# A change to a kernel

A Trainium2 kernel in raw Bass. Each change is traced through the code before it is run; then its result is given, and at the end why.

## The inputs

From the reference program:

~~~python
kernel_name = 'mk_adj_preln_d4_adj_r2_2770e9'
~~~

The reference program's inputs, by name, type and shape:

~~~text
x: float32 [16, 512, 128]
adj: float32 [512, 512]
L0_gnn_alpha_train: float32 [512]
L0_gnn_w: float32 [128, 128]
L0_gnn_d: float32 [128]
L0_gnn_fc_in_w: float32 [128, 128]
L0_gnn_fc_in_b: float32 [128]
L1_gnn_W1: float32 [128, 128]
L1_gnn_b1: float32 [128]
L1_gnn_W2: float32 [128, 128]
L1_gnn_b2: float32 [128]
L2_gnn_W1: float32 [256, 128]
L2_gnn_b1: float32 [256]
L2_gnn_g1: float32 [256]
L2_gnn_be1: float32 [256]
L2_gnn_W2: float32 [128, 256]
L2_gnn_b2: float32 [128]
L2_gnn_g2: float32 [128]
L2_gnn_be2: float32 [128]
L3_gnn_Wg0: float32 [128, 128]
L3_gnn_bg0: float32 [128]
L3_gnn_Wg1: float32 [128, 128]
L3_gnn_bg1: float32 [128]
L3_gnn_Wih: float32 [4, 512, 128]
L3_gnn_Whh: float32 [4, 512, 128]
L3_gnn_bih: float32 [4, 512]
L3_gnn_bhh: float32 [4, 512]
~~~

## The kernel

This version passes the check below. Parts that the changes do not touch are left out, as marked.

~~~python
from contextlib import ExitStack, contextmanager
import numpy as np
import concourse.bass as bass
from concourse import mybir
F32 = mybir.dt.float32
U32 = mybir.dt.uint32
ALU = mybir.AluOpType
ACT = mybir.ActivationFunctionType
AX = mybir.AxisListType
ds = bass.ds
P = 128
NB = 16
N = 512
KB = N // P
D = 128
# ... lines 16 to 20 left out
NEWTON = 8
BIG = 1e30
FAR = -10.0
TOL = 8.0 * 2.0 ** -24
# ... lines 25 to 52 stand in the diff
    return (0, 2, 3) if k == 0 else (0, 2, 1, 3)
def gates_upto(k):
    return 0 if k == 0 else 4 * k - 1
def gates_before(p):
    return sum(NB // nbt // 2 * gates_upto(q) for q, nbt, _ in LSTM_PLAN if q < p)
def parts_before(p):
    return sum(NB // nbt // 2 * 4 * (q - 1) for q, nbt, _ in LSTM_PLAN if q < p)
# ... lines 60 to 68 left out
def _pack(name, n):
    COLS[name] = (sum(c for _, c in COLS.values()), n)
# ... lines 71 to 73 left out
NCOLS = sum(c for _, c in COLS.values())
class Chain:
    def __init__(self, eng, sem):
        self.eng, self.sem, self.n = eng, sem, 0
    def go(self, ins):
        ins.then_inc(self.sem, 1)
        self.n += 1
# ... lines 81 to 86 stand in the diff
    def restart(self):
        self.wait()
        self.eng.sem_clear(self.sem)
        self.n = 0
    @contextmanager
    def loop(self, count):
        self.restart()
        with self.eng.Fori(0, count) as i:
            yield i
            self.restart()
def build(nc, t, out):
    with ExitStack() as ctx:
        def sb(name, shape, dt=F32):
            return ctx.enter_context(nc.sbuf_tensor(name, shape, dt))
        def sem(name):
            return ctx.enter_context(nc.semaphore(name))
        X = sb("X", [P, NB, KB, D])
# ... lines 104 to 107 left out
        WK = sb("WK", [P, 2 * KB, N])
        A = WK[:, 0:KB, :]
        below = WK[:, KB:2 * KB, :]
        adjT = sb("adjT", [P, KB, N])
        ahT = sb("ahT", [P, KB, N])
        eye = sb("eye", [P, KB, N + 1])
        LT = sb("LT", [P, KB, N])
        V = sb("V", [P, KB, N])
# ... lines 116 to 118 left out
        ones = sb("ones", [P, P])
# ... lines 120 to 126 left out
        sm = sb("sm", [P, 64, 4])
        stat = sb("stat", [P, 2, NB, 6])
        lnst = sb("lnst", [P, NB * KB, 6])
        lnmv = sb("lnmv", [P, NB * KB, 2])
# ... lines 131 to 143 stand in the diff
        erow = sb("erow", [P, N + 1])
        srow = sb("srow", [P, N + 1])
        rsrow = sb("rsrow", [P, N])
        bn = sb("bn", [P, 16])
        ps = ctx.enter_context(nc.psum_tensor("ps", [P, 8, 512], F32))
        Hf = H[:, :, :, :].rearrange("p b k d -> p (b k d)")
        def big(base, k):
            return base[:, k * KB * N:(k + 1) * KB * N].rearrange("p (k n) -> p k n", k=KB)
        DO, RR, TT, LE = (big(Hf, k) for k in range(4))
# ... lines 153 to 161 stand in the diff
        def lstm_buf(k, n):
            return Hf[:, k * N:(k + n) * N].rearrange("p (s n) -> p s n", s=n)
        gates = [lstm_buf(0, 4), lstm_buf(4, 4)]
        cell, ctanh, hid, ig = (lstm_buf(8 + 2 * k, 2) for k in range(4))
        B0 = A.rearrange("p k (b d) -> p (k b d)", d=D).rearrange("p (b k d) -> p b k d", b=4, k=KB)
# ... lines 167 to 170 left out
        def r_row(k):
            return (urow, qrow)[k // 4][0:1, (k % 4) * D:(k % 4 + 1) * D]
# ... lines 173 to 177 left out
        ident = same[:, 0, :]
        WihT = V[:, :, :]
        WhhT = QT[:, :, :]
        names = ("loaded", "lstm_loaded", "stored", "dchain", "achain", "pchain",
                 "ones_ready",
                 "pre_row", "pre_sqrt_in", "pre_sqrt_out", "pre_diag", "pre_row2",
# ... lines 184 to 193 stand in the diff
                 "wy_ps", "wy_sb", "w_ps", "w_sb", "back_ps", "back_done", "ut_ps", "ut_sb",
                 "agg_ps", "agg_sb", "h1_ps", "h1_sb", "o_ps", "o_sb", "l1_ps", "l1_done",
                 "c_agg_ps", "c_agg_sb", "c_y_ps", "c_y_seen", "bn1_in", "bn1_out",
# ... lines 197 to 202 left out
        S = {n: sem(n) for n in names}
        gate_ps = [sem(f"gate_ps{s}") for s in range(2)]
        gate_sb = [sem(f"gate_sb{s}") for s in range(2)]
        cell_ready = [sem(f"cell_ready{s}") for s in range(2)]
        cell_tanh = [sem(f"cell_tanh{s}") for s in range(2)]
        hid_ready = [sem(f"hid_ready{s}") for s in range(2)]
# ... lines 209 to 225 left out
        LOADS = 12
        block = ctx.enter_context(nc.Block())
        @block.sync
        def _(sp):
            for dst, src in ((A, t["adj"]), (adjT[:], t["adjT"]), (eye[:], t["eye"]), (below, t["below"]),
                             (cols[:], t["cols"]), (wts[:, 0:11, :], t["wts"]), (rows[:], t["rows"]),
                             (same[:], t["same"]), (middle[:], t["middle"])):
                sp.dma_start(dst, src).then_inc(S["loaded"], 16)
            for q in range(3):
                a, b = (0, 6, 11, 16)[q], (0, 6, 11, 16)[q + 1]
                sp.dma_start(X[:, a:b], t["x"][:, a:b]).then_inc(S["loaded"], 16)
# ... lines 237 to 239 left out
            for b in range(0, NB, 4):
                sp.wait_ge(S["out_ready"], b + 4)
                sp.dma_start(out[:, b:b + 4], X[:, b:b + 4]).then_inc(S["stored"], 16)
            sp.wait_ge(S["stored"], 16 * 4)
        @block.tensor
        def _(pe):
            mm = nc.tensor.matmul
            def turn(dst, src):
                return nc.tensor.transpose(dst, src, ident)
            pe.wait_ge(S["loaded"], 16 * LOADS)
# ... lines 250 to 253 left out
            for k in range(2):
                pe.wait_ge(S["pre_diag"], k + 1)
                mm(ps[:, 1 + k, :], ones[:], (qrow, urow)[k][:], start=True, stop=True).then_inc(S["pre_row2"], 1)
            pe.wait_ge(S["pre_diag"], 3)
            mm(ps[:, 3, :], ones[:], qrow[:], start=True, stop=True).then_inc(S["pre_row2"], 1)
            pe.wait_ge(S["m2_in"], 1)
            mm(ps[:, 4, 0:D], W["wT"], urow[:, 0:D], start=True, stop=True).then_inc(S["m2_ps"], 1)
# ... lines 261 to 294 left out
            def euler_tile(t):
# ... lines 296 to 301 left out
                if k is None:
                    pe.wait_ge(S["x0_ready"], 4 * g + j + 1)
                    for nb in range(KB):
                        m = turn(ps[:, bank, nb * P:(nb + 1) * P], B0[:, j, nb, :])
# ... lines 306 to 308 left out
                if k < EULER:
                    for mb in range(KB):
                        mm(ps[:, bank, :], LT[:, mb, j * P:(j + 1) * P], state(k + 1)[:, :, mb, :],
                           start=(mb == 0), stop=False, skip_group_check=True)
                if k == 0:
                    mm(ps[:, bank, :], ident, w_of[EULER % 2][:, j, :].unsqueeze(1).broadcast_to([P, 4, D]),
                       start=False, stop=False, skip_group_check=True)
                for q in range(4):
                    m = mm(ps[:, bank, q * D:(q + 1) * D], x0T[:, q, j * P:(j + 1) * P],
# ... lines 318 to 379 stand in the diff
                    mm(ps[:, c, :], ones[:], DG_[:, c, :], start=True, stop=True).then_inc(S["row_ready"], 1)
                if lv == 0:
                    for u in range(EULER):
# ... lines 383 to 430 left out
            for q in reversed(range(KB)):
# ... lines 432 to 442 left out
                mm(ps[:, 5, :], MM[:, 3, c], urow[:], start=True, stop=True).then_inc(S["w_ps"], 1)
# ... lines 444 to 543 left out
            for p, nbt, nw in LSTM_PLAN:
                turns = NB // nbt // 2
                M = nbt * nw
# ... lines 547 to 549 left out
                for i in range(turns):
                    for k in range(p):
                        n = i * p + (base + k)
                        done = i * gates_upto(p) + (gates_before(p) + gates_upto(k))
                        for s in range(2):
                            if done > 0:
                                pe.wait_ge(gate_sb[s], done)
# ... lines 557 to 567 left out
            with pe.Fori(0, NB // 2) as i:
                for s in range(2):
                    pe.wait_ge(S["st4"], 2 * i + s + 1)
                    for nb in range(KB):
                        m = turn(ps[:, 4 * s, nb * P:(nb + 1) * P], HS[:, s, nb * P:(nb + 1) * P])
# ... lines 573 to 575 left out
        def _(pool):
            def stage(staged, used):
                with pool.Fori(0, NB // 2) as i:
                    for s in range(2):
                        nc.gpsimd.tensor_copy(HS[:, s, :].rearrange("p (k d) -> p k d", k=KB),
                                              H[:, ds(i * 2 + s, 1), :, :].rearrange("p o k d -> p (o k) d"))\
                            .then_inc(staged, 1)
                    pool.wait_ge(used, i * 2 + 2)
# ... lines 584 to 601 stand in the diff
                for nb in range(KB):
                    pool.wait_ge(S["eu_sb"], (g + 1) * TILES - KB + nb + 1)
                    xb = X[:, 4 * g:4 * g + 4, nb, :]
                    g_.tensor_tensor(xb, xb, B1[:, :, nb, :], ALU.add).then_inc(S["x_added"], 1)
# ... lines 606 to 620 left out
        def _(act):
            fn = nc.scalar.activation
            def ln_root(k):
                act.wait_ge(S["ln_in"], 2 * k + 1)
                fn(lnc[:, 1, :], lnc[:, 0, :], ACT.Sqrt).then_inc(S["ln_root"], 1)
            def ln(k):
                ln_root(k)
                act.wait_ge(S["ln_in"], 2 * k + 2)
                for b in range(NB):
                    for nb in range(KB):
                        c = b * KB + nb
                        m = fn(H[:, b, nb, :], X[:, b, nb, :], ACT.Relu, bias=lnc[:, 3, c:c + 1],
                               scale=lnc[:, 2, c:c + 1])
                    m.then_inc(S["ln_out"], 1)
            act.wait_ge(S["loaded"], 16 * LOADS)
            fn(al[:], wcol["alpha"], ACT.Sigmoid).then_inc(S["alpha_sig"], 1)
            act.wait_ge(S["pre_sqrt_in"], 1)
            fn(sm[:, 2:4, :], sm[:, 0:2, :], ACT.Sqrt).then_inc(S["pre_sqrt_out"], 1)
            ln_root(0)
            def table_fill():
# ... lines 641 to 643 left out
                fn(ST[:, 0, D:D + 1], wcol["fcb"], ACT.Copy).then_inc(S["table_sb"], 1)
# ... lines 645 to 650 left out
            def table_out():
# ... lines 652 to 654 left out
                fn(qrow[0:1, :], ps[0:1, 7, :], ACT.Copy).then_inc(S["table_sb"], 1)
            def w_evict(u):
                act.wait_ge(S["w_tile_ps"], u + 1)
                fn(w_of[u % 2], ps[:, 4 + u % 2, :].rearrange("p (k d) -> p k d", k=KB), ACT.Copy).then_inc(S["w_tile_sb"], 1)
            def euler_input(g):
                if g == 0:
                    act.wait_ge(S["ln_in"], 2)
                for q in range(4):
                    for nb in range(KB):
                        c = (4 * g + q) * KB + nb
                        m = fn(B0[:, q, nb, :], X[:, 4 * g + q, nb, :], ACT.Relu, bias=lnc[:, 3, c:c + 1],
                               scale=lnc[:, 2, c:c + 1])
                    m.then_inc(S["x0_ready"], 1)
            def euler_evict(t):
# ... lines 669 to 672 left out
                if k is None:
                    fn(x0T[:, j, :], ps[:, 4 + t % 4, :], ACT.Copy).then_inc(S["eu_sb"], 1)
                    return
                if k == EULER and j == 0 and g > 0:
# ... lines 677 to 707 stand in the diff
                for i in range(NEWTON):
                    act.wait_ge(S["disc_ready"], lv * (NEWTON + 1) + i + 1)
                    fn(small("root"), small("disc"), ACT.Sqrt).then_inc(S["sqrt_ready"], 1)
# ... lines 711 to 724 left out
                fn(small("root"), small("disc"), ACT.Sqrt).then_inc(S["sqrt_ready"], 1)
                act.wait_ge(S["vt_ps"], lv + 1)
                fn(TT[:, :, 0:w], ps[:, 0:4, 0:w], ACT.Copy).then_inc(S["vt_sb"], 1)
# ... lines 728 to 736 left out
            fn(U[:, :, :], ps[:, 0:4, :], ACT.Copy).then_inc(S["z_ready"], 1)
            act.wait_ge(S["x_added"], 4 * KB)
            with act.Fori(0, LOCAL) as l:
                act.wait_ge(S["y_ps"], l + 1)
                fn(XT_[:, 0:2, :], ps[:, 5:7, :], ACT.Copy).then_inc(S["y_sb"], 1)
            for n in range(KB):
                act.wait_ge(S["vtr_ps"], n + 1)
                fn(VTs, ps[:, 7, :], ACT.Copy).then_inc(S["vtr_sb"], 1)
                act.wait_ge(S["wy_ps"], n + 1)
                fn(urow[:], ps[:, 4, :], ACT.Copy).then_inc(S["wy_sb"], 1)
                act.wait_ge(S["w_ps"], n + 1)
                fn(qrow[:], ps[:, 5, :], ACT.Copy).then_inc(S["w_sb"], 1)
            act.wait_ge(S["ut_ps"], 1)
            fn(UT[:, :, :], ps[:, 0:4, :], ACT.Copy).then_inc(S["ut_sb"], 1)
            ln(1)
            with act.Fori(0, NB // 2) as i:
                for s in range(2):
                    act.wait_ge(S["agg_ps"], i * 2 + s + 1)
                    fn(AG[:, s, :], ps[:, 4 * s, :], ACT.Copy).then_inc(S["agg_sb"], 1)
                for s in range(2):
                    act.wait_ge(S["h1_ps"], i * 2 + s + 1)
                    fn(HR[:, s, :], ps[:, 4 * s + 1, :], ACT.Relu, bias=wcol["b1"]).then_inc(S["h1_sb"], 1)
# ... lines 759 to 765 left out
            fn(bn[:, 4:6], bn[:, 2:4], ACT.Sqrt).then_inc(S["bn1_root"], 1)
            act.wait_ge(S["bn1_in"], 2)
            with act.Fori(0, NB // 2) as i:
                for s in range(2):
                    act.wait_ge(S["d_y_ps"], i * 2 + s + 1)
                    for h in range(2):
                        fn(RL[:, 2 * s + h, :], ps[:, 4 * s + h, :], ACT.Relu, bias=bn[:, 8 + h:9 + h],
                           scale=bn[:, 6 + h:7 + h]).then_inc(S["d_r_sb"], 1)
            act.wait_ge(S["bn2_in"], 1)
            fn(bn[:, 2:3], bn[:, 1:2], ACT.Sqrt).then_inc(S["bn2_root"], 1)
            act.wait_ge(S["bn2_in"], 2)
            with act.Fori(0, NB // 2) as i:
                for s in range(2):
                    fn(RL[:, s, :], H[:, ds(i * 2 + s, 1), :, :].rearrange("p o k d -> p (o k d)"), ACT.Identity,
                       bias=bn[:, 5:6], scale=bn[:, 4:5]).then_inc(S["e_sb"], 1)
                act.wait_ge(S["e_ps"], i * 2 + 2)
            ln(3)
            with act.Fori(0, NB // 2) as i:
                for s in range(2):
                    act.wait_ge(S["g_agg_ps"], i * 2 + s + 1)
                    fn(RL[:, s, :], ps[:, 4 * s, :], ACT.Copy).then_inc(S["g_agg_sb"], 1)
# ... lines 787 to 789 left out
                for s in range(2):
                    act.wait_ge(S["g_agg2_ps"], i * 2 + s + 1)
                    fn(RL[:, 2 + s, :], ps[:, 4 * s + 2, :], ACT.Copy).then_inc(S["g_agg2_sb"], 1)
# ... lines 793 to 798 left out
            for p, nbt, nw in LSTM_PLAN:
                turns, M = NB // nbt // 2, nbt * nw
                for i in range(turns):
                    for k in range(p):
                        n = i * p + (base + k)
                        done = i * gates_upto(p) + (gates_before(p) + gates_upto(k))
                        for s in range(2):
                            for j, q in enumerate(gate_order(k)):
                                act.wait_ge(gate_ps[s], done + (j + 1))
                                if k == 0 and q == 3:
                                    act.wait_ge(hid_ready[s], n)
                                fn(gates[s][:, q, 0:M], ps[:, 4 * s + q, 0:M], ACT.Tanh if q == 2 else ACT.Sigmoid,
                                   bias=lbias[:, 4 * (p - 1) + q:4 * (p - 1) + q + 1]).then_inc(gate_sb[s], 1)
# ... lines 812 to 815 left out
        def _(dve):
            v = nc.vector
            ch = Chain(dve, S["dchain"])
            go, step = ch.go, ch.step
            tt, ts_, stt = v.tensor_tensor, v.tensor_scalar, v.scalar_tensor_tensor
            def ttr(out, a, b, acc, scale=1.0, init=0.0):
                return v.tensor_tensor_reduce(out=out, in0=a, in1=b, scale=scale, scalar=init, op0=ALU.mult,
                                              op1=ALU.add, accum_out=acc)
            def ln(k):
                for c in range(NB * KB):
                    go(v.bn_stats(lnst[:, c, :], X[:, c // KB, c % KB, :]))
                ch.wait()
                for c in range(NB * KB):
                    go(v.bn_aggr(lnmv[:, c, :], lnst[:, c, :]))
                ch.wait()
# ... lines 831 to 833 left out
                stt(lnc[:, 3, :], lnmv[:, :, 0], -1.0, lnc[:, 2, :], ALU.mult, ALU.mult).then_inc(S["ln_in"], 1)
# ... lines 835 to 840 left out
            v.memset(ones[:], 1.0).then_inc(S["ones_ready"], 1)
            dve.wait_ge(S["loaded"], 16 * LOADS)
# ... lines 843 to 846 left out
            ch.wait()
# ... lines 848 to 863 left out
            diagonal(qrow, dinv).then_inc(S["pre_diag"], 1)
            diagonal(urow, dinv2).then_inc(S["pre_diag"], 1)
# ... lines 866 to 869 left out
            ch.wait()
# ... lines 871 to 882 left out
            diagonal(qrow, al[:]).then_inc(S["pre_diag"], 1)
# ... lines 884 to 887 left out
            step(ts_(xcol[:, 0:1], wcol["d"], 0.0, 1.0, ALU.max, ALU.min))
            ts_(urow[:, 0:D], W["wT"], xcol[:, 0:1], None, ALU.mult).then_inc(S["m2_in"], 1)
            dve.wait_ge(S["m2_ps"], 1)
            step(ts_(W["M2"], ident, 1.0 - DT, None, ALU.mult))
            step(stt(W["M2"], ps[:, 4, 0:D], DT, W["M2"], ALU.mult, ALU.add))
            dve.wait_ge(S["pre_row"], 1)
            v.tensor_copy(rsrow[:], ps[:, 0, :]).then_inc(S["lt_ready"], 1)
            tt(lbias[:], wcol["bih"], wcol["bhh"], ALU.add).then_inc(S["lstm_bias"], 1)
            ln(0)
# ... lines 897 to 984 stand in the diff
            for b in range(KB):
                go(v.tensor_copy(QT[:, b, b * P:(b + 1) * P], ident))
            ch.wait()
            go(ts_(srow[:, 1:N], erow_s[:, 0:N - 1], 0.0, 2.0, ALU.is_le, ALU.mult))
            go(stt(erow[:, 0:N], erow_s, -1.0, erow_s, ALU.mult, ALU.max))
            step(v.tensor_copy(qrow[:], drow))
            step(ts_(srow[:, 1:N], srow[:, 1:N], -1.0, None, ALU.add))
            step(tt(qrow[:], qrow[:], erow[:, 0:N], ALU.subtract))
            step(tt(qrow[:, 1:N], qrow[:, 1:N], erow[:, 0:N - 1], ALU.subtract))
            for b in range(KB):
                go(ttr(TT[:, b, 0:P], qrow[:, b * P:(b + 1) * P], ident, small("D")[:, b:b + 1]))
            ch.wait()
            v.tensor_copy(tsc[:, 14:15], ones[:, 0:1]).then_inc(S["tri_done"], 1)
            def merge(lv, w, l):
# ... lines 999 to 1001 left out
                def each(f):
                    for jb in range(KB):
                        go(f(jb))
                    ch.wait()
# ... lines 1006 to 1020 left out
                def together(*ops):
                    for f in ops:
                        go(f())
                    ch.wait()
# ... lines 1025 to 1028 left out
                if w == P:
# ... lines 1030 to 1039 left out
                    ch.wait()
                else:
# ... lines 1042 to 1048 left out
                    ch.wait()
# ... lines 1050 to 1216 left out
            with ch.loop(LOCAL) as l:
# ... lines 1218 to 1220 left out
                mb = m.unsqueeze(1).broadcast_to([P, KB, P])
                tt(blk(MM[:, 0, :]), blk(upper), mb, ALU.mult).then_inc(S["gram_sb"], 1)
                tt(blk(MM[:, 1, :]), blk(lower), mb, ALU.mult).then_inc(S["gram_sb"], 1)
# ... lines 1224 to 1226 left out
                v.tensor_copy(tsc[:, 0:1], tsc[:, 1:2]).then_inc(S["x_upd"], 1)
# ... lines 1228 to 1235 left out
            with dve.Fori(0, NB // 2) as i:
# ... lines 1237 to 1240 left out
                for s in range(2):
                    dve.wait_ge(S["l1_ps"], i * 2 + s + 1)
                    xb = X[:, ds(i * 2 + s, 1), :, :].rearrange("p o k d -> p (o k d)")
                    tt(xb, xb, ps[:, 4 * s + 3, :], ALU.add).then_inc(S["l1_done"], 1)
# ... lines 1245 to 1283 left out
            with dve.Fori(0, NB // 2) as i:
                for s in range(2):
                    dve.wait_ge(S["e_ps"], i * 2 + s + 1)
                    xb = X[:, ds(i * 2 + s, 1), :, :].rearrange("p o k d -> p (o k d)")
# ... lines 1288 to 1292 left out
            for p, nbt, nw in LSTM_PLAN:
                turns, M = NB // nbt // 2, nbt * nw
                for i in range(turns):
                    for k in range(p):
                        n = i * p + (base + k)
                        done = i * gates_upto(p) + (gates_before(p) + gates_upto(k))
# ... lines 1299 to 1320 left out
            with dve.Fori(0, NB // 2) as i:
                for s in range(2):
                    dve.wait_ge(S["out_ps"], i * 2 + s + 1)
                    xb = X[:, ds(i * 2 + s, 1), :, :].rearrange("p o k d -> p (o k d)")
                    tt(xb, xb, ps[:, 4 * s, :], ALU.add).then_inc(S["out_ready"], 1)
def kernel(**inputs):
# ... lines 1327 to 1331 left out
    def blocks(m):
# ... lines 1333 to 1366 left out
~~~

## The check

Each version is built for the chip and then run in the instruction-level simulator with its race detector on. The run must end, and the outputs must be finite and agree with the reference within bounds. A version can fail by a data race, a semaphore race, a deadlock, NaN or inf, wrong values, a read of memory that it has not written, or a refusal by the build. The simulator fills memory that was never written with NaN and refuses most reads of bytes that still belong to an earlier tile.

## Change 1, to the kernel above

~~~diff
--- before.py
+++ after.py
@@ -25,28 +25,11 @@
 TIE = 2.0 ** -24
 EPS = 1e-5
 SKIPS = 4
-REFLECTIONS = N - 2
-PANEL = P // 2
+PANEL = 16
 PANELS = N // PANEL
-def turns_of(p):
-    k, turns = p * PANEL // P, min(PANEL, REFLECTIONS - p * PANEL) // 2
-    if p % 2 == 0 or p == PANELS - 1:
-        return [(0, turns, k)]
-    return [(0, turns - 1, k), (turns - 1, 1, k + 1)]
-def xcol_base(k, b):
-    return KB + sum(P * (KB - q) for q in range(k)) - k * P * (KB - k) - (KB - 1 - b)
-def reflections(eng, ch, step):
-    def panel(p):
-        k = p * PANEL // P
-        for first, count, kb in turns_of(p):
-            if count == 1:
-                for s in range(2):
-                    step(p, p * PANEL + 2 * first + s, 2 * first + s, s, k, kb)
-                continue
-            with (ch.loop(count) if ch else eng.Fori(0, count)) as t:
-                for s in range(2):
-                    step(p, t * 2 + (p * PANEL + s), t * 2 + s, s, k, kb)
-    return panel
+NS = 2 * PANEL
+def panel_rows(p):
+    return range(max(1, p * PANEL), min((p + 1) * PANEL, N - 1))
 LSTM_PLAN = [(p, {1: 1, 2: 2, 3: 2, 4: 4}[p], N // p) for p in range(1, SKIPS + 1)]
 UNITS = sum(NB // nbt // 2 * p for p, nbt, _ in LSTM_PLAN)
 def gate_order(k):
@@ -81,6 +64,11 @@
     def step(self, ins):
         self.go(ins)
         self.wait()
+    def mark(self, ins):
+        self.go(ins)
+        return self.n
+    def need(self, n):
+        self.eng.wait_ge(self.sem, n)
     def wait(self):
         if self.n:
             self.eng.wait_ge(self.sem, self.n)
@@ -131,13 +119,18 @@
         lnc = sb("lnc", [P, 4, NB * KB])
         xcol = sb("xcol", [P, 4])
         tsc = sb("tsc", [P, 16])
-        mark = sb("mark", [P, 1])
-        ecol = sb("ecol", [P, 4])
-        zeros = sb("zeros", [P, 4])
-        selc = sb("selc", [P, 2])
-        craw = sb("craw", [P, 1])
-        cy = sb("cy", [P, 1])
-        cg = sb("cg", [P, 1])
+        SI = sb("SI", [P, KB, NS + 1])
+        SO = sb("SO", [P, KB, NS])
+        E = sb("E", [P, KB, 2])
+        TMP = sb("TMP", [P, 2 * KB * NS])
+        WG = sb("WG", [P, 2 * KB])
+        yv = sb("yv", [P, KB])
+        gv = sb("gv", [P, KB])
+        xm = sb("xm", [P, KB])
+        ymn = sb("ymn", [P, KB])
+        sz = sb("sz", [P, KB])
+        jk = sb("jk", [P, 3, KB])
+        dots = sb("dots", [P, 3])
         srow_u = sb("srow_u", [P, N])
         urow = sb("urow", [P, N])
         qrow = sb("qrow", [P, N])
@@ -153,9 +146,7 @@
         VV, DG_, MM, XT_ = (big(C[:, :], k) for k in range(4))
         zrow, z2row = DG_[:, 3, :], DG_[:, 0, :]
         VTs = XT_[:, 2, :]
-        stack, MN, ms, junk = VV[:, 0, :], VV[:, 1, 0:P], DO[:, 0, :], DO[:, 1, :]
-        xr = VV[:, 2:4, :]
-        grow, marked = TT[:, 0, :], TT[:, 1, :]
+        SIT, SOT = VV[0:NS, 0, :], VV[0:NS, 1, :]
         drow, erow_s = DO[:, 2, :], DO[:, 3, :]
         HS, HS2, AG, HR, OO = (WK[:, 2 * k:2 * k + 2, :] for k in (0, 3, 1, 2, 3))
         RL = WK[:, 2:6, :]
@@ -184,10 +175,8 @@
                  "ln_in", "ln_out",
                  "m2_in", "m2_ps", "lt_ready", "tri_done", "table_in", "table_ps", "table_sb", "w_tile_ps", "w_tile_sb",
                  "x0_ready", "eu_ps", "eu_sb", "x_added",
-                 "zeroed_all", "row0_ps", "x_ready", "xcol_ps", "xcol_ready", "craw_ready", "cy_ps", "cy_ready",
-                 "norm_ready", "root_ready", "s_ready", "ay_ps", "zeroed", "q_ready", "k_ready", "stack_ready",
-                 "cg_ps", "cg_ready", "g_ps", "g_ready", "u_marked", "q_marked",
-                 "ms_ps", "ms_ready", "panel_ps", "panel_added",
+                 "tri_zeroed", "d0_ps", "x_ready", "e_ready", "coef_ps", "norm_ready", "root_ready", "ay_ps", "dots_in", "dots_ps",
+                 "uz_in", "uz_ps", "saved", "so_ready", "sit_ps", "sot_ps", "sit_sb", "sot_sb", "panel_ps",
                  "diag_ready", "row_ready", "disc_ready", "sqrt_ready", "v_ready", "vt_ps", "vt_sb",
                  "qn_ps", "qn_sb",
                  "zt_ps", "z_ready", "gram_ps", "gram_sb", "y_ps", "y_sb", "z2_ps", "x_upd", "vtr_ps", "vtr_sb",
@@ -318,62 +307,67 @@
                            W["fcT"] if k == EULER else G[:, k, :], start=(k == EULER and q == 0), stop=(q == 3), skip_group_check=True)
                 m.then_inc(S["eu_ps"], 1)
             pe.wait_ge(S["lt_ready"], 1)
-            def row_select(s, k, kb):
-                mm(ps[:, 3 - s, k * P:N], selc[:, 1 - s:2 - s].broadcast_to([P, P]), A[:, kb, k * P:N],
-                   start=True, stop=False, skip_group_check=True)
-            def keep_clock(k, n):
-                for _ in range(n if k < KB - 1 else 0):
-                    mm(ps[:, 7, k * P:N], ident, eye[:, 0, k * P:N], start=True, stop=True)
-            def row_weights(p, i):
-                pe.wait_ge(S["stack_ready"], i + (p + 1))
-                mm(ps[:, 5, 0:1], MN, stack[:, ds(i + 1, 1)], start=True, stop=True).then_inc(S["cg_ps"], 1)
-            def add_row(i, s, k):
-                pe.wait_ge(S["cg_ready"], i + 1)
-                mm(ps[:, 2 + s, k * P:N], cg[:, 0:1].broadcast_to([P, P]), stack[:, k * P:N],
-                   start=False, stop=True, skip_group_check=True).then_inc(S["g_ps"], 1)
-            def reflect(p, i, j, s, k, kb):
+            def spread(tile, b, c):
+                return tile[:, b, c:c + 1].broadcast_to([P, P])
+            def keep_clock(n):
+                mm(ps[:, 7, 0:n], ident, eye[:, 0, 0:n], start=True, stop=True)
+            def coefficients(r, j, k):
                 for b in range(k, KB):
-                    if b == KB - 1 and k < KB - 1:
-                        row_weights(p, i)
-                        pe.wait_ge(S["craw_ready"], i + 1)
-                        mm(ps[:, 4, 0:1], MN, craw[:], start=True, stop=True).then_inc(S["cy_ps"], 1)
-                    pe.wait_ge(S["xcol_ready"], i * (KB - k) + xcol_base(k, b))
-                    mm(ps[:, 1, k * P:N], xcol[:, b:b + 1].broadcast_to([P, P]), A[:, b, k * P:N],
-                       start=(b == k), stop=False, skip_group_check=True)
-                if k == KB - 1:
-                    row_weights(p, i)
-                    pe.wait_ge(S["craw_ready"], i + 1)
-                    mm(ps[:, 4, 0:1], MN, craw[:], start=True, stop=True).then_inc(S["cy_ps"], 1)
-                add_row(i, s, k)
-                pe.wait_ge(S["cy_ready"], i + 1)
-                mm(ps[:, 1, k * P:N], cy[:, 0:1].broadcast_to([P, P]), stack[:, k * P:N],
-                   start=False, stop=True, skip_group_check=True).then_inc(S["ay_ps"], 1)
-                keep_clock(k, 1)
-                pe.wait_ge(S["zeroed"], i + 1)
-                row_select(s, k, kb)
-                keep_clock(k, 3)
-            pe.wait_ge(S["zeroed_all"], 1)
-            mm(ps[:, 1, :], ident[:, 0:1].broadcast_to([P, P]), A[:, 0, :], start=True, stop=True)\
-                .then_inc(S["row0_ps"], 1)
-            pe.wait_ge(S["x_ready"], 1)
-            mm(ps[:, 2, :], ident[:, 1:2].broadcast_to([P, P]), A[:, 0, :],
-               start=True, stop=False, skip_group_check=True)
-            panel = reflections(pe, None, reflect)
+                    mm(ps[:, 0, 0:2 * j + 1], spread(SI, b, 2 * j), SI[:, b, 0:2 * j + 1],
+                       start=(b == k), stop=(b == KB - 1), skip_group_check=True)
+                pe.wait_ge(S["e_ready"], r)
+                mm(ps[:, 0, P:P + 2 * j + 1], spread(E, k, j % 2), SI[:, k, 0:2 * j + 1],
+                   start=False, stop=True, skip_group_check=True).then_inc(S["coef_ps"], 1)
+            def matvec(j, k, blocks):
+                for nb in blocks:
+                    for mb in range(k, KB):
+                        m = mm(ps[:, 2, nb:nb + 1], A[:, mb, nb * P:(nb + 1) * P], SI[:, mb, 2 * j:2 * j + 1],
+                               start=(mb == k), stop=(mb == KB - 1), skip_group_check=True)
+                return m
+            def reflect(r, j, k):
+                pe.wait_ge(S["x_ready"], r)
+                half = (k + KB) // 2
+                if k < 2:
+                    matvec(j, k, range(k, half))
+                    coefficients(r, j, k)
+                    matvec(j, k, range(half, KB)).then_inc(S["ay_ps"], 1)
+                else:
+                    coefficients(r, j, k)
+                    matvec(j, k, range(k, KB)).then_inc(S["ay_ps"], 1)
+                keep_clock(128)
+                pe.wait_ge(S["dots_in"], r)
+                mm(ps[:, 3, 0:2], ones[:], dots[:, 0:2], start=True, stop=True).then_inc(S["dots_ps"], 1)
+                pe.wait_ge(S["uz_in"], r)
+                mm(ps[:, 4, 0:1], ones[:], dots[:, 2:3], start=True, stop=True).then_inc(S["uz_ps"], 1)
+                keep_clock(128)
+            def panel_update(p):
+                k = (p + 1) * PANEL // P
+                for b in range(k, KB):
+                    m = turn(ps[0:NS, 5, b * P:(b + 1) * P], SI[:, b, 0:NS])
+                m.then_inc(S["sit_ps"], 1)
+                pe.wait_ge(S["so_ready"], p + 1)
+                for b in range(k, KB):
+                    m = turn(ps[0:NS, 6, b * P:(b + 1) * P], SO[:, b, 0:NS])
+                m.then_inc(S["sot_ps"], 1)
+                pe.wait_ge(S["sit_sb"], p + 1)
+                pe.wait_ge(S["sot_sb"], p + 1)
+                for b in range(k, KB):
+                    mm(ps[:, b, k * P:N], SOT[:, b * P:(b + 1) * P], SIT[:, k * P:N], start=True, stop=True)\
+                        .then_inc(S["panel_ps"], 1)
+            pe.wait_ge(S["tri_zeroed"], 1)
+            mm(ps[:, 1, 0:1], ident[:, 0:1].broadcast_to([P, P]), A[:, 0, 0:1], start=True, stop=True)\
+                .then_inc(S["d0_ps"], 1)
             for p in range(PANELS):
-                panel(p)
-                if p == PANELS - 1:
-                    row_weights(p, REFLECTIONS)
-                    add_row(REFLECTIONS, 0, KB - 1)
-                    break
-                k = (p + 1) * PANEL // P
-                pe.wait_ge(S["stack_ready"], (p + 1) * PANEL + p + 1)
-                mm(ps[:, 6, k * P:N], MN, stack[:, k * P:N], start=True, stop=True).then_inc(S["ms_ps"], 1)
-                pe.wait_ge(S["ms_ready"], p + 1)
-                for b in range(k, KB):
-                    m = mm(ps[:, 4 + b, k * P:N], stack[:, b * P:(b + 1) * P], ms[:, k * P:N], start=True, stop=True)
-                m.then_inc(S["panel_ps"], 1)
-                pe.wait_ge(S["panel_added"], p + 1)
-                row_select(1, k, turns_of(p)[-1][2])
+                for r in panel_rows(p):
+                    reflect(r, r % PANEL, r // P)
+                if p < PANELS - 1:
+                    panel_update(p)
+            pe.wait_ge(S["x_ready"], N - 1)
+            pe.wait_ge(S["e_ready"], N - 1)
+            mm(ps[:, 0, P:P + NS - 1], spread(E, KB - 1, 1), SI[:, KB - 1, 0:NS - 1],
+               start=True, stop=True).then_inc(S["coef_ps"], 1)
+            pe.wait_ge(S["dots_in"], N - 1)
+            mm(ps[:, 3, 0:1], ones[:], dots[:, 0:1], start=True, stop=True).then_inc(S["dots_ps"], 1)
             def merge(lv, w):
                 for c in range(3):
                     pe.wait_ge(S["diag_ready"], lv * 3 + c + 1)
@@ -584,18 +578,12 @@
             ch = Chain(pool, S["pchain"])
             go, step = ch.go, ch.step
             g_ = nc.gpsimd
-            def reflect(p, i, j, s, k, kb):
-                pool.wait_ge(S["s_ready"], i + 1)
-                go(g_.tensor_tensor(mark[:], ident[:, ds(j, 1)], ident[:, ds(j + PANEL, 1)], ALU.add))
-                go(g_.tensor_copy(selc[:, 1 - s:2 - s], ident[:, ds(i + (2 - kb * P), 1)]))
-                step(g_.tensor_copy(ecol[:, k:KB].unsqueeze(2), eye[:, k:KB, ds(i + 1, 1)]))
-                step(g_.tensor_scalar(ecol[:, k:KB], ecol[:, k:KB], tsc[:, 7:8], None, ALU.mult))
-                step(g_.tensor_tensor(V[:, k:KB, ds(i, 1)], ecol[:, k:KB].unsqueeze(2), xcol[:, k:KB].unsqueeze(2), ALU.add))
-                pool.wait_ge(S["ay_ps"], i + 1)
-                g_.tensor_copy(A[:, k:KB, ds(i + 1, 1)], zeros[:, k:KB].unsqueeze(2)).then_inc(S["zeroed"], 1)
-            panel = reflections(pool, ch, reflect)
-            for p in range(PANELS):
-                panel(p)
+            pool.wait_ge(S["loaded"], 16 * LOADS)
+            for r in range(1, N):
+                k, c = (r - 1) // P, r % 2
+                if r > 1:
+                    pool.wait_ge(S["x_ready"], r - 1)
+                g_.tensor_copy(E[:, k:KB, c:c + 1], eye[:, k:KB, r:r + 1]).then_inc(S["e_ready"], 1)
             pool.wait_ge(S["tri_done"], 1)
             g_.memset(x0T[:, :, :], 0.0).then_inc(S["table_in"], 1)
             for g in range(4):
@@ -677,31 +665,21 @@
                     act.wait_ge(S["x_added"], KB * g)
                 fn(state(k)[:, :, j, :], ps[:, 4 + t % 4, :].rearrange("p (b d) -> p b d", b=4), ACT.Copy)\
                     .then_inc(S["eu_sb"], 1)
-            def row_weights(i):
-                act.wait_ge(S["cg_ps"], i + 1)
-                fn(cg[:], ps[:, 5, 0:1], ACT.Copy).then_inc(S["cg_ready"], 1)
-            def reflect(p, i, j, s, k, kb):
-                w = slice(k * P, N)
-                act.wait_ge(S["norm_ready"], i + 1)
-                fn(tsc[:, 1:2], tsc[:, 0:1], ACT.Sqrt).then_inc(S["root_ready"], 1)
-                row_weights(i)
-                act.wait_ge(S["cy_ps"], i + 1)
-                fn(cy[:], ps[:, 4, 0:1], ACT.Copy).then_inc(S["cy_ready"], 1)
-                act.wait_ge(S["g_ps"], i + 1)
-                fn(grow[:, w], ps[:, 2 + s, w], ACT.Copy).then_inc(S["g_ready"], 1)
-                act.wait_ge(S["s_ready"], i + 1)
-                fn(marked[0:PANEL, w], xr[0:PANEL, s, w], ACT.Copy).then_inc(S["u_marked"], 1)
-                act.wait_ge(S["q_ready"], i + 1)
-                fn(marked[PANEL:P, w], qrow[PANEL:P, w], ACT.Identity, scale=tsc[PANEL:P, 8:9]).then_inc(S["q_marked"], 1)
-            panel = reflections(act, None, reflect)
+            def reflect(r, j, k):
+                act.wait_ge(S["norm_ready"], r)
+                fn(tsc[:, 1:2], tsc[:, 2:3], ACT.Sqrt).then_inc(S["root_ready"], 1)
+                act.wait_ge(S["uz_in"], r)
+                fn(erow_s[:, r - 1:r], tsc[:, 7:8], ACT.Copy)
+                fn(srow_u[:, r - 1:r], tsc[:, 8:9], ACT.Copy)
+                fn(V[:, k:KB, r - 1:r], SI[:, k:KB, 2 * j:2 * j + 1], ACT.Copy).then_inc(S["saved"], 1)
+            act.wait_ge(S["tri_zeroed"], 1)
             for p in range(PANELS):
-                panel(p)
-                if p == PANELS - 1:
-                    row_weights(REFLECTIONS)
-                    break
-                k = (p + 1) * PANEL // P
-                act.wait_ge(S["ms_ps"], p + 1)
-                fn(ms[:, k * P:N], ps[:, 6, k * P:N], ACT.Copy).then_inc(S["ms_ready"], 1)
+                for r in panel_rows(p):
+                    reflect(r, r % PANEL, r // P)
+                if p < PANELS - 1:
+                    k = (p + 1) * PANEL // P
+                    act.wait_ge(S["sit_ps"], p + 1)
+                    fn(SIT[:, k * P:N], ps[0:NS, 5, k * P:N], ACT.Copy).then_inc(S["sit_sb"], 1)
             def merge(lv, w):
                 if lv == 0:
                     table_fill()
@@ -897,88 +875,134 @@
             go(v.memset(V[:], 0.0))
             go(v.memset(srow_u[:], 1.0))
             go(v.memset(erow_s, 0.0))
-            go(v.memset(zeros[:], 0.0))
+            go(v.memset(SI[:], 0.0))
+            go(v.memset(SO[:], 0.0))
             ch.wait()
-            v.tensor_copy(tsc[:, 0:1], ones[:, 0:1]).then_inc(S["zeroed_all"], 1)
-            def clear_stack():
-                go(v.memset(stack, 0.0))
-                go(ts_(MN[:, 0:PANEL], ident[:, PANEL:P], -1.0, None, ALU.mult))
-                go(ts_(MN[:, PANEL:P], ident[:, 0:PANEL], -1.0, None, ALU.mult))
-                ch.wait()
-                v.tensor_copy(tsc[:, 13:14], ones[:, 0:1]).then_inc(S["stack_ready"], 1)
-            def column_and_norm(s, k):
+            step(tt(SI[:, :, 2:3], A[:, :, 0:1], below[:, :, 0:1], ALU.mult))
+            v.tensor_copy(tsc[:, 0:1], ones[:, 0:1]).then_inc(S["tri_zeroed"], 1)
+            v.tensor_copy(tsc[:, 3:4], ones[:, 0:1]).then_inc(S["x_ready"], 1)
+            dve.wait_ge(S["d0_ps"], 1)
+            go(v.tensor_copy(drow[:, 0:1], ps[:, 1, 0:1]))
+            def column(tile, k, c):
+                return tile[:, k:KB, c:c + 1].rearrange("p b o -> p (b o)")
+            def corrections(j, vecs, k):
+                nv, nb, n = len(vecs), KB - k, 2 * j
+                out = TMP[:, 0:nv * nb * n].rearrange("p (v b c) -> p v b c", v=nv, b=nb)
+                so = SO[:, k:KB, 0:n].unsqueeze(1).broadcast_to([P, nv, nb, n])
+                co = ps[:, 0, :].rearrange("p (v c) -> p v c", c=P)[:, vecs[0]:vecs[-1] + 1, 0:n]                    .unsqueeze(2).broadcast_to([P, nv, nb, n])
+                return out, tt(out, so, co, ALU.mult)
+            def reduced(out, vecs, k):
+                nv, nb = len(vecs), KB - k
+                return v.tensor_reduce(WG[:, 0:nv * nb].rearrange("p (v b) -> p v b", v=nv), out, AX.X, ALU.add)
+            def reflect(p, r, j, k, prev):
+                nb, last = KB - k, j == PANEL - 1 and p < PANELS - 1
+                x, z = column(SI, k, 2 * j), column(SI, k, 2 * j + 1)
+                e, a, mask = column(E, k, r % 2), column(A, k, r), column(below, k, r)
+                y, g, xb, yb, szv = yv[:, k:KB], gv[:, k:KB], xm[:, k:KB], ymn[:, k:KB], sz[:, k:KB]
+                n2, x1 = ps[:, 0, 2 * j:2 * j + 1], ps[:, 0, P + 2 * j:P + 2 * j + 1]
+                ay, xy, y1, uz = ps[:, 2, k:KB], ps[:, 3, 0:1], ps[:, 3, 1:2], ps[:, 4, 0:1]
+                root, nsq, sg, rc, c1, un, nbeta, s_, nib, u1, sn, uy, cc, k2, yd = (
+                    tsc[:, n:n + 1] for n in (1, 2, 3, 4, 5, 6, 7, 8, 9, 10, 11, 12, 13, 14, 15))
+                if prev:
+                    ch.need(prev)
+                dve.wait_ge(S["coef_ps"], r)
+                ts_(nsq, n2, 1e-33, None, ALU.add).then_inc(S["norm_ready"], 1)
+                if j > 0:
+                    out, m = corrections(j, (0, 1), k)
+                    m_prod = ch.mark(m)
+                go(ts_(sg, x1, 0.0, -0.5, ALU.is_ge, ALU.add))
+                go(tt(xb, x, mask, ALU.mult))
+                if j > 0:
+                    ch.need(m_prod)
+                    m_red = ch.mark(reduced(out, (0, 1), k))
+                dve.wait_ge(S["root_ready"], r)
+                m_rc = ch.mark(v.reciprocal(rc, root))
+                if j > 0:
+                    ch.need(m_red)
+                    go(tt(g, a, WG[:, nb:2 * nb], ALU.add))
+                else:
+                    go(v.tensor_copy(g, a))
+                ch.need(m_rc)
+                m_c1 = ch.mark(stt(c1, rc, nsq, root, ALU.mult, ALU.add))
+                dve.wait_ge(S["ay_ps"], r)
+                if j > 0:
+                    m_y = ch.mark(tt(y, ay, WG[:, 0:nb], ALU.add))
+                else:
+                    m_y = ch.mark(v.tensor_copy(y, ay))
+                if r > 1:
+                    dve.wait_ge(S["saved"], r - 1)
+                ch.need(m_c1)
+                m_nb = ch.mark(tt(nbeta, c1, sg, ALU.mult))
+                ch.need(m_y)
+                go(ttr(jk[:, 0, k:KB], x, y, dots[:, 0:1]))
+                ttr(jk[:, 1, k:KB], e, y, dots[:, 1:2]).then_inc(S["dots_in"], 1)
+                ch.need(m_nb)
+                m_un = ch.mark(stt(un, x1, nbeta, nbeta, ALU.add, ALU.mult))
+                go(tt(u1, x1, nbeta, ALU.add))
+                go(stt(z, g, nbeta, y, ALU.mult, ALU.add))
+                ch.need(m_un)
+                m_s = ch.mark(v.reciprocal(tsc[:, 8:10], tsc[:, 6:8]))
+                m_u = ch.mark(stt(x, e, nbeta, x, ALU.mult, ALU.add))
+                ch.need(m_s)
+                go(stt(yb, y, nib, mask, ALU.mult, ALU.mult))
+                ch.need(m_u)
+                ttr(jk[:, 2, k:KB], x, z, dots[:, 2:3]).then_inc(S["uz_in"], 1)
+                go(tt(sn, s_, nib, ALU.mult))
+                go(ts_(column(SO, k, 2 * j + 1), x, s_, -1.0, ALU.mult, ALU.mult))
+                m_sn = ch.mark(ts_(szv, z, s_, None, ALU.mult))
+                dve.wait_ge(S["dots_ps"], r)
+                m_uy = ch.mark(stt(uy, nbeta, y1, xy, ALU.mult, ALU.add))
+                go(ts_(yd, y1, nib, None, ALU.mult))
+                ch.need(m_uy)
+                m_cc = ch.mark(tt(cc, uy, sn, ALU.mult))
+                ch.need(m_cc)
+                m = stt(column(SI, k, 2 * j + 2), xb, cc, yb, ALU.mult, ALU.subtract)
+                if last:
+                    go(m)
+                else:
+                    m.then_inc(S["x_ready"], 1)
+                go(stt(drow[:, r:r + 1], u1, cc, yd, ALU.mult, ALU.subtract))
+                dve.wait_ge(S["uz_ps"], r)
+                m_k2 = ch.mark(ts_(k2, uz, s_, s_, ALU.mult, ALU.mult))
+                ch.need(m_k2)
+                m = stt(column(SO, k, 2 * j), x, k2, szv, ALU.mult, ALU.subtract)
+                if last:
+                    m.then_inc(S["so_ready"], 1)
+                    return None
+                return ch.mark(m)
+            def panel_update(p):
+                k = (p + 1) * PANEL // P
+                dve.wait_ge(S["sit_ps"], p + 1)
+                dve.wait_ge(S["saved"], (p + 1) * PANEL - 1)
+                go(v.tensor_copy(column(SI, k, 0), column(SI, k, NS)))
+                dve.wait_ge(S["sot_ps"], p + 1)
+                v.tensor_copy(SOT[:, k * P:N], ps[0:NS, 6, k * P:N]).then_inc(S["sot_sb"], 1)
+                done = sum(KB - (q + 1) * PANEL // P for q in range(p))
                 for b in range(k, KB):
-                    ttr(urow[:, b * P:(b + 1) * P], xr[:, s, b * P:(b + 1) * P], ident, xcol[:, b:b + 1])\
-                        .then_inc(S["xcol_ready"], 1)
-                ttr(junk[:, k * P:N], xr[:, s, k * P:N], xr[:, s, k * P:N], tsc[:, 0:1], init=1e-33)\
-                    .then_inc(S["norm_ready"], 1)
-            dve.wait_ge(S["row0_ps"], 1)
-            go(v.tensor_copy(xr[:, 0, :], ps[:, 1, :]))
-            step(v.tensor_copy(A[:, :, 0:1], zeros[:].unsqueeze(2)))
-            step(v.tensor_copy(drow[:, 0:1], xr[:, 0, 0:1]))
-            v.tensor_copy(xr[:, 0, 0:1], zeros[:, 0:1]).then_inc(S["x_ready"], 1)
-            dve.wait_ge(S["x_ready"], 1)
-            column_and_norm(0, 0)
-            clear_stack()
-            def reflect(p, i, j, s, k, kb):
-                w = slice(k * P, N)
-                x, q, g = xr[:, s, w], qrow[:, w], grow[:, w]
-                root, x1, sg, q1, c1, c2, u1, kap, xd = (tsc[:, n:n + 1] for n in (1, 2, 3, 4, 5, 11, 12, 14, 15))
-                nbeta, s_, nib, uq = (tsc[:, n:n + 1] for n in (7, 8, 9, 10))
-                go(v.tensor_copy(x1, xr[:, s, ds(i + 1, 1)]))
-                dve.wait_ge(S["stack_ready"], i + (p + 1))
-                ttr(junk[:, w], stack[:, w], x, craw[:]).then_inc(S["craw_ready"], 1)
-                ch.wait()
-                go(ts_(sg, x1, 0.0, -0.5, ALU.is_ge, ALU.add))
-                dve.wait_ge(S["root_ready"], i + 1)
-                step(v.reciprocal(c1, root))
-                step(stt(c1, c1, tsc[:, 0:1], root, ALU.mult, ALU.add))
-                step(tt(nbeta, c1, sg, ALU.mult))
-                go(tt(xr[:, s, ds(i + 1, 1)], x1, nbeta, ALU.add))
-                go(tt(u1, x1, nbeta, ALU.add))
-                step(stt(tsc[:, 6:7], x1, nbeta, nbeta, ALU.add, ALU.mult))
-                v.reciprocal(tsc[:, 8:10], tsc[:, 6:8]).then_inc(S["s_ready"], 1)
-                go(v.tensor_copy(erow_s[:, ds(i, 1)], nbeta))
-                dve.wait_ge(S["s_ready"], i + 1)
-                go(v.tensor_copy(srow_u[:, ds(i, 1)], s_))
-                dve.wait_ge(S["g_ready"], i + 1)
-                dve.wait_ge(S["ay_ps"], i + 1)
-                stt(q, g, nbeta, ps[:, 1, w], ALU.mult, ALU.add).then_inc(S["q_ready"], 1)
-                dve.wait_ge(S["q_ready"], i + 1)
-                go(v.tensor_copy(q1, qrow[:, ds(i + 1, 1)]))
-                ttr(junk[:, w], x, q, uq).then_inc(S["k_ready"], 1)
-                step(stt(urow[:, w], q, nib, g, ALU.mult, ALU.subtract))
-                dve.wait_ge(S["k_ready"], i + 1)
-                go(ts_(c2, uq, nib, q1, ALU.mult, ALU.subtract))
-                go(ts_(kap, uq, s_, s_, ALU.mult, ALU.mult))
-                step(v.tensor_copy(xd, urow[:, ds(i + 1, 1)]))
-                dve.wait_ge(S["u_marked"], i + 1)
-                go(tt(c2, c2, s_, ALU.mult))
-                go(v.tensor_copy(urow[:, ds(i + 1, 1)], zeros[:, 0:1]))
-                step(v.tensor_copy(xr[:, s, ds(i + 1, 1)], zeros[:, 0:1]))
-                stt(xr[:, 1 - s, w], x, c2, urow[:, w], ALU.mult, ALU.subtract).then_inc(S["x_ready"], 1)
-                go(stt(drow[:, ds(i + 1, 1)], u1, c2, xd, ALU.mult, ALU.subtract))
-                dve.wait_ge(S["zeroed"], i + 1)
-                dve.wait_ge(S["x_ready"], i + 2)
-                column_and_norm(1 - s, k)
-                dve.wait_ge(S["q_marked"], i + 1)
-                go(stt(stack[:, w], marked[:, w], mark[:], stack[:, w], ALU.mult, ALU.add))
-                step(stt(MN[:, ds(j, 1)], ident[:, ds(j, 1)], kap, ident[:, ds(j + PANEL, 1)], ALU.mult, ALU.subtract))
-                v.tensor_copy(stack[:, ds(i + 1, 1)], zeros[:, 0:1]).then_inc(S["stack_ready"], 1)
-            panel = reflections(dve, ch, reflect)
+                    dve.wait_ge(S["panel_ps"], done + b - k + 1)
+                    m = tt(A[:, b, k * P:N], A[:, b, k * P:N], ps[:, b, k * P:N], ALU.add)
+                    if b == KB - 1:
+                        m.then_inc(S["x_ready"], 1)
+                    else:
+                        go(m)
             for p in range(PANELS):
-                panel(p)
+                ch.restart()
+                prev = None
+                for r in panel_rows(p):
+                    prev = reflect(p, r, r % PANEL, r // P, prev)
                 if p < PANELS - 1:
-                    k = (p + 1) * PANEL // P
-                    dve.wait_ge(S["panel_ps"], p + 1)
-                    for b in range(k, KB):
-                        go(tt(A[:, b, k * P:N], A[:, b, k * P:N], ps[:, 4 + b, k * P:N], ALU.add))
-                    ch.wait()
-                    v.tensor_copy(tsc[:, 13:14], ones[:, 0:1]).then_inc(S["panel_added"], 1)
-                    clear_stack()
-            dve.wait_ge(S["g_ps"], REFLECTIONS + 1)
-            go(ts_(erow_s[:, N - 2:N - 1], xr[:, 0, N - 1:N], -1.0, None, ALU.mult))
-            go(v.tensor_copy(drow[:, N - 1:N], ps[:, 2, N - 1:N]))
+                    panel_update(p)
+            ch.wait()
+            dve.wait_ge(S["coef_ps"], N - 1)
+            out, m = corrections(PANEL - 1, (1,), KB - 1)
+            step(m)
+            step(reduced(out, (1,), KB - 1))
+            step(tt(gv[:, KB - 1:KB], A[:, KB - 1, N - 1:N], WG[:, 0:1], ALU.add))
+            tt(dots[:, 0:1], gv[:, KB - 1:KB], E[:, KB - 1, 1:2], ALU.mult).then_inc(S["dots_in"], 1)
+            dve.wait_ge(S["saved"], N - 2)
+            go(ts_(erow_s[:, N - 2:N - 1], ps[:, 0, P + NS - 2:P + NS - 1], -1.0, None, ALU.mult))
+            dve.wait_ge(S["dots_ps"], N - 1)
+            go(v.tensor_copy(drow[:, N - 1:N], ps[:, 3, 0:1]))
             go(v.memset(erow[:], 0.0))
             go(v.memset(srow[:], 1.0))
             step(v.memset(QT[:], 0.0))
~~~

### Trace

1. The diff, hunk by hunk.
   - Constants: PANEL 64 to 16, PANELS = 32, NS = 32; `panel_rows` gives r = 1..510. `turns_of`, `xcol_base`, `reflections` and REFLECTIONS go.
   - `Chain` gains `mark` and `need`.
   - Tiles: SI, SO, E, TMP, WG, yv, gv, xm, ymn, sz, jk and dots come in; mark, ecol, zeros, selc, craw, cy and cg go.
   - SIT and SOT are VV[0:32, 0/1]. The semaphore list changes.
   - PE: coefficients in bank 0, matvec in bank 2, dots in 3 and 4, transposes in 5 and 6, panel product in banks k..3.
   - Pool fills E. ACT does the root, the saves and SIT. DVE is rewritten, with a new tail.

2. Counts of `x_ready`. One increment comes before the loop. `reflect` adds one for each r unless `last`, and then `panel_update` adds one at b == 3. Panel 0 has r = 1..15: the value is 15 before r = 15, the update makes it 16, and PE waits for 16 at r = 16. Panel 31 has r = 496..510, so j is at most 14 and `last` is never true; r = 510 makes 511. PE's `wait_ge(S["x_ready"], N - 1)` is met. `coef_ps`, `dots_in` and `dots_ps` each reach 510 plus one in the tail, equal to the tail's waits.

3. Can a cross-engine cycle form? At r, DVE needs coef_ps (x_ready r, e_ready r), root_ready (ACT after norm_ready), ay_ps, dots_ps r and uz_ps r (PE after dots_in r and uz_in r), and saved r-1 (ACT after uz_in r-1). Pool for r needs only x_ready r-1. In an update, PE issues sit_ps first and then waits so_ready, which DVE has raised before it waits sit_ps. ACT's SIT copy needs only sit_ps. No cycle.

4. `panel_ps` rises once per b. p = 0..6 have k = 0 and add 4 each, so p = 7 (k = 1) starts at done = 28 and waits 29, 30, 31. p = 8 has k = 1 and starts at 31. The formula agrees.

5. Does PE overwrite a bank that DVE still reads? Bank 0 at r+1 is written after x_ready r+1. DVE's last bank-0 reads are `m_un` and `u1`, both earlier in its FIFO. Bank 2 is read before `dots_in`. Bank 3 is rewritten after dots_in r+1, past `uy` and `yd`. Bank 4 is read by `k2` after x_ready, but PE writes it only after uz_in r+1. Panel products enter banks 0..3 after so_ready, DVE's last operation of the panel. Banks k..3 are then read before `x_ready` is raised on b = 3. Bank 5 is guarded by sit_sb, bank 6 by sot_sb.

6. Accumulation bits. The first coefficient matmul has `start=(b == k)`, which clears bank 0's bits; later ones add in columns 0..2j. The E matmul has start=False at columns P onward, where the bits are clear, so it overwrites, as the Trainium skill's PSUM page states. In bank 2 each nb restarts; data of finished columns stays because only bits are cleared. Groups for different nb never interleave.

7. Same-engine reads after writes on DVE, which the Vector page says DRAIN does not protect. `nsq` has no chain count, but root_ready comes from ACT after norm_ready. `need(m_c1)` covers sg and g. `need(m_y)` covers y. `need(m_un)` precedes the reciprocal of tsc[6:8]. `need(m_u)` comes after z's count. `need(m_uy)` covers sn and szv, `need(m_cc)` covers yd. `need(m_k2)` precedes the SO write, and its mark is awaited as `prev` at r+1. The x_ready write is read again only after coef_ps. When last, `go(m)` into column 32 precedes m_k2, whose wait covers the column copy in `panel_update`.

8. First trip r = 1, j = 1. SI column 2 holds A[:, :, 0] times below, awaited by `step`. Columns 0, 1 and SO 0:2 are zero from memset. The moving slice is 0:3, the corrections n = 2. All written. In a later panel, j = 0 skips corrections and reads only SI 0:1, which the copy of column 32 fills. Stale higher columns are outside every slice.

9. Does Pool overwrite E in use? For r it writes column r%2 after x_ready r-1, raised after DVE's e reads and PE's E matmul of r-2. At r = 128 Pool has k = 0 and readers need blocks 1..3, a subset. Different columns of neighbouring r do not overlap.

10. ACT's saves. They run after uz_in r and read tsc[7], tsc[8] and u. DVE rewrites tsc[7] and tsc[8] at r+1 only after `wait_ge(S["saved"], r - 1)` in that trip, which is the earlier reflection. Overwriting SI column 0 waits for (p+1)*16-1, the panel's last r. Memsets of V, srow_u and erow_s precede tri_zeroed.

11. PE reads both dots columns after `dots_in`, raised on the second ttr only. DVE is strict FIFO, and the first ttr is older. Later rewrites follow dots_ps and uz_ps.

12. Algebra. c1 = 2·root, sg = ±0.5, un = (x1+nbeta)·nbeta = |u|²/2, so s = 2/|u|². z = nbeta·g + y = A·u. SO pairs (k2·u − s·z, −s·u) with SI (u, z) give −s·z·uᵀ − s·u·zᵀ + s²(uᵀz)·u·uᵀ, the two-sided update. Since H·e_r = −x/nbeta, the next column is −y·nib + nib·s·(uᵀy)·u; masked, u becomes xb, matching `xb*cc - yb`. The diagonal is u1·cc − y1·nib. Tail: P+30 holds the last x element, and n = 30 uses columns 0..29. sn = s·nib could overflow only for a near-zero column norm, which ordinary rounding makes unlikely.

13. Operands. The correction has three free dims, [2, nb, n], and one PSUM tensor input. `stt(uy, nbeta, y1, xy)` has one PSUM tensor and a pointer scalar. TMP needs 2·4·30 = 240 of 256 columns, WG 8 of 8. Transposes give [32, 128] from partition 0. Pool touches only SBUF. SBUF growth is about 2.2 KiB; a full total cannot be formed from the printed lines. Whether left-out lines still name removed tiles, or write `below` first, is not visible.

14. Tail. SI column 30 comes from r = 510. `ch.wait()` covers its SO writes. The gv product reads E after coef_ps 511, which followed e_ready 511. Erow's last column follows saved 510.

15. Forecast: counts, guards and algebra close. The riskiest new access is the SO read in the corrections right after the previous k2 write, closed by `ch.need(prev)`. What remains is builder treatment of the single-column rearrange and unseen uses of removed names. A pass is expected.

Verdict before the run: it passes the check (chance of passing: 83 in 100).

### Result

The version passed the check.

## Why change 1 passed

A near version failed with a data race:

~~~text
PsumBankConflict: PSUM bank conflict (core 0): Activation READ(ps) and the earlier DVE READ(ps) both use PSUM bank 0, partitions 0-31, and nothing orders them: the earlier instruction is DVE instruction #213 and engine Activation is only synchronized with DVE instructions through #210.
Prior Instruction I-19243 : DVE TensorScalarPtr out=[dt.float32@tsc_set+3:[[16, 128], [1, 1]]] in=[dt.float32@ps_set+130:[[4096, 128], [1, 1]], 0, -0.5] op0=AluOpType.is_ge reverse0=False op1=AluOpType.add reverse1=False apply_transpose=False is_tensor_scalar_addr=False is_scalar_tensor_tensor=False is_tensor_tensor_scan=False negate_second_output=False  update:S[dchain]++1
[cut]
~~~

From that version to this one (the hunks that bear on the fault; 2 others are left out):

~~~diff
--- before.py
+++ after.py
@@ -176,5 +176,5 @@
                  "m2_in", "m2_ps", "lt_ready", "tri_done", "table_in", "table_ps", "table_sb", "w_tile_ps", "w_tile_sb",
                  "x0_ready", "eu_ps", "eu_sb", "x_added",
-                 "tri_zeroed", "d0_ps", "x_ready", "e_ready", "coef_ps", "root_ready", "ay_ps", "dots_in", "dots_ps",
+                 "tri_zeroed", "d0_ps", "x_ready", "e_ready", "coef_ps", "norm_ready", "root_ready", "ay_ps", "dots_in", "dots_ps",
                  "uz_in", "uz_ps", "saved", "so_ready", "sit_ps", "sot_ps", "sit_sb", "sot_sb", "panel_ps",
                  "diag_ready", "row_ready", "disc_ready", "sqrt_ready", "v_ready", "vt_ps", "vt_sb",
@@ -667,8 +667,8 @@
                     .then_inc(S["eu_sb"], 1)
             def reflect(r, j, k):
-                act.wait_ge(S["coef_ps"], r)
-                fn(tsc[:, 1:2], ps[:, 0, 2 * j:2 * j + 1], ACT.Sqrt, bias=tsc[:, 2:3]).then_inc(S["root_ready"], 1)
+                act.wait_ge(S["norm_ready"], r)
+                fn(tsc[:, 1:2], tsc[:, 2:3], ACT.Sqrt).then_inc(S["root_ready"], 1)
                 act.wait_ge(S["uz_in"], r)
-                fn(erow_s[:, r - 1:r], tsc[:, 5:6], ACT.Copy)
+                fn(erow_s[:, r - 1:r], tsc[:, 7:8], ACT.Copy)
                 fn(srow_u[:, r - 1:r], tsc[:, 8:9], ACT.Copy)
                 fn(V[:, k:KB, r - 1:r], SI[:, k:KB, 2 * j:2 * j + 1], ACT.Copy).then_inc(S["saved"], 1)
@@ -903,9 +902,10 @@
                 n2, x1 = ps[:, 0, 2 * j:2 * j + 1], ps[:, 0, P + 2 * j:P + 2 * j + 1]
                 ay, xy, y1, uz = ps[:, 2, k:KB], ps[:, 3, 0:1], ps[:, 3, 1:2], ps[:, 4, 0:1]
-                root, sg, rc, c1, un, nbeta, s_, nib, u1, sn, uy, cc, k2, yd = (
-                    tsc[:, n:n + 1] for n in (1, 3, 4, 5, 6, 7, 8, 9, 10, 11, 12, 13, 14, 15))
+                root, nsq, sg, rc, c1, un, nbeta, s_, nib, u1, sn, uy, cc, k2, yd = (
+                    tsc[:, n:n + 1] for n in (1, 2, 3, 4, 5, 6, 7, 8, 9, 10, 11, 12, 13, 14, 15))
                 if prev:
                     ch.need(prev)
                 dve.wait_ge(S["coef_ps"], r)
+                ts_(nsq, n2, 1e-33, None, ALU.add).then_inc(S["norm_ready"], 1)
                 if j > 0:
                     out, m = corrections(j, (0, 1), k)
@@ -924,5 +924,5 @@
                     go(v.tensor_copy(g, a))
                 ch.need(m_rc)
-                m_c1 = ch.mark(stt(c1, rc, n2, root, ALU.mult, ALU.add))
+                m_c1 = ch.mark(stt(c1, rc, nsq, root, ALU.mult, ALU.add))
                 dve.wait_ge(S["ay_ps"], r)
                 if j > 0:
~~~

The easiest place to break was the column norm in bank 0. `coef_ps` releases DVE to read that bank several times: the corrections, `sg` from `x1`, then `m_un` and `u1`. Here ACT does not touch it. DVE runs `ts_(nsq, n2, 1e-33, None, ALU.add).then_inc(S["norm_ready"], 1)`, and ACT waits for `norm_ready` and takes the root of `tsc[:, 2:3]` in SBUF.

In the near version ACT waited for `coef_ps` too and read `ps[:, 0, 2 * j:2 * j + 1]`, so one semaphore released both engines onto bank 0. The message names DVE's read at `ps_set+130` with `is_ge` and -0.5. That is the `sg` operation at j = 1, where P + 2j = 130. ACT was synchronized with DVE only through #210, and the read is #213. The ACT instruction is cut from the print; the likely one is the `ACT.Sqrt` read.

The rule stands in the message and in the Trainium skill's PSUM page: two engines on one bank and quadrant collide, reads against reads and different columns included.

The near version also saved `tsc[:, 5:6]`, which is `c1`, where `nbeta` sits in column 7. That would be a value fault (not run).

On a chip. No chip run of this version is shown, and a pass in the simulator leaves that open.

The trace in hindsight. The forecast was right, but the risk that the near run exposed was only half closed. Step 7 noted that "root_ready comes from ACT after norm_ready", for data order. Step 5 asked only whether PE overwrites a bank that DVE reads, and never ACT against DVE in bank 0.

Step 5 is false in "so_ready, DVE's last operation of the panel": the SI copy, the SOT copy out of bank 6 and the A additions out of banks k..3 follow it. Its guard still holds, since DVE's reads of banks 0, 2, 3 and 4 for that panel are earlier.

Steps 2, 4, 8, 13 and 14 recount correctly. Step 13's doubts about space and left-out uses of removed names are settled by the pass.

To carry over. When a change lets one semaphore release two engines, list every PSUM bank each then reads, reads against reads included; here moving the operand to SBUF through one engine, with its own semaphore, removed the collision.
